# A change to a kernel

A Trainium2 kernel in Tile. Each change is traced through the code before it is run; then its result is given, and at the end why.

## The reference

~~~python
import numpy as np
import jax
import jax.numpy as jnp
def _softmax(x, axis=-1):
    return jax.nn.softmax(x, axis=axis)
def _gelu(x):
    return jax.nn.gelu(x, approximate=True)
def _silu(x):
    return jax.nn.silu(x)
def _sigmoid(x):
    return jax.nn.sigmoid(x)
def _layernorm(x, axis=-1, eps=1e-05):
    m = jnp.mean(x, axis=axis, keepdims=True)
    v = jnp.var(x, axis=axis, keepdims=True)
    return (x - m) / jnp.sqrt(v + eps)
def _scatter_add(tgt, idx, src, axis=0):
    return tgt.at[idx].add(src)
def _segment_sum(src, seg, n):
    return jax.ops.segment_sum(src, seg, n)
kernel_name = 'mk_cond_resid_d1_seqx_r4_8c6c49'
def setup_inputs(seed: int=0):
    np.random.seed(seed)
    _w = jnp.asarray
    def _rec_inputs():
        import jax
        import jax.numpy as jnp
        _rk = jax.random.key(seed)
        x = -0.0002928 + 1 * jax.random.normal(jax.random.fold_in(_rk, 1), (64, 64, 256), jnp.float32)
        _lenS = 64 - jax.random.randint(jax.random.fold_in(_rk, 7), (64,), 0, max(1, 64 // 4) + 1, jnp.int32)
        _lenS2 = 64 - jax.random.randint(jax.random.fold_in(_rk, 8), (64,), 0, max(1, 64 // 4) + 1, jnp.int32)
        cond_256 = -0.106481 + 1.03144 * jax.random.normal(jax.random.fold_in(_rk, 11), (64, 64), jnp.float32)
        return (x, cond_256)
    x, cond_256 = _rec_inputs()
    def _L0_cond_setup():
        import jax, jax.numpy as jnp
        import numpy as np
        TOP_K = 2
        EPS = 1e-06
        B, S, H, G, E, M = (2, 512, 256, 64, 8, 512)
        key = jax.random.key(seed)
        ks = jax.random.split(key, 16)
        s_h = 1.0 / np.sqrt(H)
        s_g = 1.0 / np.sqrt(G)
        s_m = 1.0 / np.sqrt(M)
        return {'x': jax.random.normal(ks[0], (B, S, H), jnp.float32), 'genre_embed': jax.random.normal(ks[1], (B, 1, G), jnp.float32), 'rms_w': jnp.ones((H,), jnp.float32), 'wg_W': jax.random.normal(ks[2], (H, E), jnp.float32) * s_h, 'wg_b': jnp.zeros((E,), jnp.float32), 'gg_W': jax.random.normal(ks[3], (G, E), jnp.float32) * s_g, 'gg_b': jnp.zeros((E,), jnp.float32), 'W1': jax.random.normal(ks[4], (E, H, M), jnp.float32) * s_h, 'b1': jnp.zeros((E, M), jnp.float32), 'W2': jax.random.normal(ks[5], (E, M, M), jnp.float32) * s_m, 'b2': jnp.zeros((E, M), jnp.float32), 'W3': jax.random.normal(ks[6], (E, M, H), jnp.float32) * s_m, 'b3': jnp.zeros((E, H), jnp.float32)}
    _L0_cond_all = _L0_cond_setup()
    _L0_cond_in = {k: v for k, v in _L0_cond_all.items() if k in ('rms_w', 'wg_W', 'wg_b', 'gg_W', 'gg_b', 'W1', 'b1', 'W2', 'b2', 'W3', 'b3')}
    del _L0_cond_all
    return {'x': x, 'cond_256': cond_256, 'L0_cond_rms_w': _L0_cond_in['rms_w'], 'L0_cond_wg_W': _L0_cond_in['wg_W'], 'L0_cond_wg_b': _L0_cond_in['wg_b'], 'L0_cond_gg_W': _L0_cond_in['gg_W'], 'L0_cond_gg_b': _L0_cond_in['gg_b'], 'L0_cond_W1': _L0_cond_in['W1'], 'L0_cond_b1': _L0_cond_in['b1'], 'L0_cond_W2': _L0_cond_in['W2'], 'L0_cond_b2': _L0_cond_in['b2'], 'L0_cond_W3': _L0_cond_in['W3'], 'L0_cond_b3': _L0_cond_in['b3']}
def reference(x, cond_256, L0_cond_rms_w, L0_cond_wg_W, L0_cond_wg_b, L0_cond_gg_W, L0_cond_gg_b, L0_cond_W1, L0_cond_b1, L0_cond_W2, L0_cond_b2, L0_cond_W3, L0_cond_b3):
    import jax
    import jax.numpy as jnp
    def _L0_cond_ref(x, genre_embed, rms_w, wg_W, wg_b, gg_W, gg_b, W1, b1, W2, b2, W3, b3):
        import jax, jax.numpy as jnp
        import numpy as np
        TOP_K = 2
        EPS = 1e-06
        E = W1.shape[0]
        var = jnp.mean(x * x, axis=-1, keepdims=True)
        xn = rms_w * (x * jax.lax.rsqrt(var + EPS))
        gate = xn @ wg_W + wg_b + (genre_embed @ gg_W + gg_b)
        gate_w = jax.nn.softmax(gate, axis=-1)
        topk_w, topk_i = jax.lax.top_k(gate_w, TOP_K)
        cw = jnp.sum(jax.nn.one_hot(topk_i, E, dtype=x.dtype) * topk_w[..., None], axis=-2)
        h1 = jax.nn.relu(jnp.einsum('bsh,ehm->bsem', x, W1) + b1)
        h2 = jax.nn.relu(jnp.einsum('bsem,emn->bsen', h1, W2) + b2)
        out_e = jnp.einsum('bsen,enh->bseh', h2, W3) + b3
        return jnp.einsum('bseh,bse->bsh', out_e, cw)
    x = x + _L0_cond_ref(x, cond_256[:, None, :], L0_cond_rms_w, L0_cond_wg_W, L0_cond_wg_b, L0_cond_gg_W, L0_cond_gg_b, L0_cond_W1, L0_cond_b1, L0_cond_W2, L0_cond_b2, L0_cond_W3, L0_cond_b3)
    return x
_drawn_inputs = setup_inputs
def setup_inputs(seed=0):
    import zlib
    import numpy as np
    out = dict(_drawn_inputs(seed))
    spreads = {'L0_cond_rms_w': (1.0, 0.2),
     'L0_cond_wg_b': (0.0, 0.1),
     'L0_cond_gg_b': (0.0, 0.1),
     'L0_cond_b1': (0.0, 0.32),
     'L0_cond_b2': (0.0, 0.1),
     'L0_cond_b3': (0.0, 0.1)}
    factors = {}
    for name, (base, spread) in spreads.items():
        noise = np.random.default_rng([zlib.crc32(name.encode()), seed]).standard_normal(out[name].shape)
        drawn = base * np.exp(spread * noise) if base else spread * noise
        out[name] = jnp.asarray(drawn.astype(out[name].dtype))
    for name, factor in factors.items():
        out[name] = (out[name] * factor).astype(out[name].dtype)
    return out
~~~

## The kernel

This version passes the check below.

~~~python
from contextlib import ExitStack
import concourse.bass as bass
import concourse.tile as tile
from concourse import mybir
from concourse.bass import ts
from concourse.masks import make_identity
from concourse._compat import with_exitstack
F32 = mybir.dt.float32
F16 = mybir.dt.float16
I32 = mybir.dt.int32
AF = mybir.ActivationFunctionType
ALU = mybir.AluOpType
AX = mybir.AxisListType
EPS = 1e-6
BIG = 3.0e38
@with_exitstack
def kernel_body(
    ctx: ExitStack,
    tc: tile.TileContext,
    x: bass.AP,
    cond: bass.AP,
    rms_w: bass.AP,
    wg_W: bass.AP,
    wg_b: bass.AP,
    gg_W: bass.AP,
    gg_b: bass.AP,
    W1: bass.AP,
    b1: bass.AP,
    W2: bass.AP,
    b2: bass.AP,
    W3: bass.AP,
    b3: bass.AP,
    out: bass.AP,
):
    nc = tc.nc
    V = nc.vector
    P = 128
    B, S, H = x.shape
    G = cond.shape[1]
    E, _, M = W1.shape
    NT = B * S
    NI = NT // P
    TPB = 4
    NG = NI // TPB
    HC = H // P
    MC = M // P
    REP = P // B
    TOPK = 2
    NA = 8
    GA = NA // TPB
    NB = NI - NA
    BT = 128
    NPAIR = NT * TOPK
    NREST = (NPAIR - TOPK * BT + E * (BT - 1)) // BT
    NSURE = (NPAIR - E * BT) // BT
    GC = 16
    NCH = TOPK * NI // GC
    xrows = x.rearrange("b s h -> (b s) h")
    orows = out.rearrange("b s h -> (b s) h")
    xr = xrows.rearrange("(p i) h -> p i h", p=P)
    our = orows.rearrange("(p i) h -> p i h", p=P)
    cwdA = tc.dram_tile([NT, E], F32, name="cwdA")
    cwdR = tc.dram_tile([NT, E], F32, name="cwdR")
    const = ctx.enter_context(tc.tile_pool(name="const", bufs=1))
    wall = ctx.enter_context(tc.tile_pool(name="wall", bufs=1))
    psum = ctx.enter_context(tc.tile_pool(name="psum", bufs=1, space=bass.MemoryType.PSUM))
    PB = [psum.tile([P, 512], F32, tag=f"pb{k}", name=f"pb{k}") for k in range(8)]
    def buf(pool, shape, name, dt=F32):
        return pool.tile(shape, dt, tag=name, name=name)
    rings = {}
    def ring(pool, shape, tag, bufs, b, dt=F32):
        if tag not in rings:
            rings[tag] = [buf(pool, shape, f"{tag}_{k}", dt) for k in range(bufs)]
        return rings[tag][b % bufs]
    rwT = const.tile([P, HC], F32, name="rwT")
    nc.scalar.dma_start(rwT, rms_w.rearrange("(c p) -> p c", p=P))
    wg_in = const.tile([P, HC, E], F32, name="wg_in")
    nc.scalar.dma_start(wg_in, wg_W.rearrange("(c p) e -> p c e", p=P))
    cond_sb = const.tile([B, G], F32, name="cond_sb")
    nc.scalar.dma_start(cond_sb, cond)
    gg_sb = const.tile([G + 2, E], F32, name="gg_sb")
    nc.scalar.dma_start(gg_sb[0:G, :], gg_W)
    nc.scalar.dma_start(gg_sb[G : G + 1, :], gg_b.unsqueeze(0))
    nc.scalar.dma_start(gg_sb[G + 1 : G + 2, :], wg_b.unsqueeze(0))
    vecs = const.tile([2 * E * MC, P], F32, name="vecs")
    b3_sb = const.tile([P, E, H], F32, name="b3_sb")
    w1a = wall.tile([P, E, HC, M], F32, name="w1a")
    w2a = wall.tile([P, E, MC, M], F32, name="w2a")
    w3a = wall.tile([P, E, MC, H], F32, name="w3a")
    big = wall.tile([P, NG - GA, TPB, H], F32, name="big")
    bigf = big.rearrange("p j k h -> p (j k h)")
    hid = wall.tile([P, 4, MC, BT], F32, name="hid")
    ident = const.tile([P, P], F32, name="ident")
    make_identity(nc, ident)
    ones = const.tile([P, P], F32, name="ones")
    nc.gpsimd.memset(ones, 1.0)
    rank = const.tile([P, E], F32, name="rank")
    nc.gpsimd.iota(rank, [[-1, E]], base=E, channel_multiplier=0, allow_small_or_imprecise_dtypes=True)
    tri = const.tile([P, P], F32, name="tri")
    nc.gpsimd.affine_select(
        out=tri, in_=ones, pattern=[[1, P]], compare_op=ALU.is_gt, fill=0.0, base=0, channel_multiplier=-1
    )
    seg = const.tile([P, E, NB], F32, name="seg")
    nc.gpsimd.memset(seg, 1.0)
    nc.gpsimd.memset(seg[:, :, 0:1], 0.0)
    segA = const.tile([P, E, NA], F32, name="segA")
    nc.gpsimd.memset(segA, 1.0)
    nc.gpsimd.memset(segA[:, :, 0:1], 0.0)
    iotx = const.tile([P, P, GC], F16, name="iotx")
    nc.gpsimd.iota(iotx, [[1, P], [0, GC]], base=0, channel_multiplier=0, allow_small_or_imprecise_dtypes=True)
    iot = const.tile([P, NREST], F32, name="iot")
    nc.gpsimd.iota(iot, [[1, NREST]], base=0, channel_multiplier=0, allow_small_or_imprecise_dtypes=True)
    OFFA = NT // 2 - 4
    assert OFFA % NI >= NA
    toka = const.tile([P, NA], F32, name="toka")
    nc.gpsimd.iota(toka, [[1, NA]], base=-OFFA, channel_multiplier=NI, allow_small_or_imprecise_dtypes=True)
    tokc = const.tile([P, NI], F32, name="tokc")
    nc.gpsimd.iota(tokc, [[1, NI]], base=-NT // 2, channel_multiplier=NI, allow_small_or_imprecise_dtypes=True)
    tokv = const.tile([P, NI], F32, name="tokv")
    tok16 = const.tile([P, NI], F16, name="tok16")
    idxA = const.tile([P, E], I32, name="idxA")
    idxR = const.tile([P, NREST], I32, name="idxR")
    ebt = const.tile([P, NREST], I32, name="ebt")
    nex = const.tile([P, 1], I32, name="nex")
    vT = const.tile([P, 2, E, MC], F32, name="vT")
    xin = [big[:, j % (NG - GA)] for j in range(NG)]
    def load_x(j):
        nc.sync.dma_start(xin[j], xr[:, ts(j, TPB), :])
    gx = ctx.enter_context(tc.tile_pool(name="gx", bufs=1))
    def t2(name, n, dt=F32):
        return buf(gx, [P, n], name, dt)
    def t3(name, n):
        return buf(gx, [P, n, E], name)
    def te(name, dt=F32):
        return buf(gx, [P, E], name, dt)
    cw8B = t3("cw8B", NI)
    warm, ggate = te("warm"), te("ggate")
    wg_sb = buf(gx, [P, HC, 32], "wg_sb")
    condT = buf(gx, [G + 2, B, REP], "condT")
    ss = t2("ss", NI)
    graw = t3("graw", NI)
    gTs = buf(gx, [P, TPB * P], "gTs")
    ohA = buf(gx, [P, P, GC], "hotA", F16)
    sqs = {"A": buf(gx, [P, H], "sqA", F16), "V": buf(gx, [P, H], "sqV", F16)}
    TB = [PB[k] for k in (0, 1, 2, 5)]
    def squares(i, eng):
        xi = xin[i // TPB][:, i % TPB, :]
        if eng == "A":
            nc.scalar.activation(sqs[eng], xi, AF.Square, accum_out=ss[:, i : i + 1])
        else:
            V.tensor_tensor_reduce(sqs[eng], xi, xi, 1.0, 0.0, ALU.mult, ALU.add, ss[:, i : i + 1])
    def turn(j, c, n, eng):
        tp, xTc = TB[n], hid[:, n].rearrange("p c t -> p (c t)")
        for k in range(TPB):
            nc.tensor.transpose(tp[:, ts(k, P)], xin[j][:, k, ts(c, P)], ident)
        if eng == "V":
            V.tensor_copy(xTc, tp)
        else:
            nc.scalar.copy(xTc, tp)
    def gates(c, bufs):
        for q, n in enumerate(bufs):
            nc.tensor.matmul(
                PB[3][32 * q : 32 * q + 32, :],
                lhsT=wg_sb[:, c, :],
                rhs=hid[:, n].rearrange("p c t -> p (c t)"),
                start=(c == 0),
                stop=(c == HC - 1),
            )
    def upright(nq):
        R = 32 * nq
        nc.scalar.copy(gTs[0:R, :], PB[3][0:R, :])
        gtp = PB[4][:, 0 : TPB * R].rearrange("p (k r) -> p k r", k=TPB)
        for k in range(TPB):
            nc.tensor.transpose(gtp[:, k], gTs[0:R, ts(k, P)], ident[0:R, 0:R])
        return gtp.rearrange("p k (q e) -> p q k e", q=nq)[:, :, :, 0:E]
    class Part:
        def __init__(self, z, i0, i1):
            self.i0, self.i1, self.n, self.z = i0, i1, i1 - i0, z
            n = self.n
            self.t = {a: t2(f"{a}{z}", n) for a in ("var", "root", "y", "t", "rstd", "m1", "m2", "top", "den", "d2")}
            self.gate, self.w = t3(f"gate{z}", n), t3(f"w{z}", n)
            self.oh, self.pr = (buf(gx, [P, TOPK, n, E], f"{a}{z}") for a in ("oh", "pr"))
            self.inc = buf(gx, [P, E, n], f"inc{z}")
            self.seg = segA if z == "A" else seg
            self.off = PB[6][:, 128 : 128 + 2 * E].rearrange("p (a e) -> p a e", a=2)
            self.cw8 = cw8B[:, i0:i1, :] if z == "B" else t3("cw8A", n)
        def over_e(self, t):
            return t.unsqueeze(2).to_broadcast([P, self.n, E])
        def over_i(self, t):
            return t.unsqueeze(1).to_broadcast([P, self.n, E])
        def norm(self):
            var, root, y, t, rstd = (self.t[a] for a in ("var", "root", "y", "t", "rstd"))
            V.tensor_scalar(var, ss[:, self.i0 : self.i1], 1.0 / H, EPS, ALU.mult, ALU.add)
            nc.scalar.activation(root, var, AF.Sqrt)
            V.reciprocal(y, root)
            V.tensor_tensor(t, var, y, ALU.mult)
            V.tensor_tensor(t, t, y, ALU.mult)
            V.tensor_scalar(t, t, -0.5, 1.5, ALU.mult, ALU.add)
            V.tensor_tensor(rstd, y, t, ALU.mult)
        def choose(self, raw):
            m1, m2, top = (self.t[a] for a in ("m1", "m2", "top"))
            gate, left, rstd = self.gate, self.pr[:, 0], self.t["rstd"]
            if raw is None:
                V.tensor_tensor(gate, graw[:, self.i0 : self.i1, :], self.over_e(rstd), ALU.mult)
            else:
                q = raw.shape[1]
                V.tensor_tensor(
                    gate.rearrange("p (q k) e -> p q k e", q=q),
                    raw,
                    self.over_e(rstd).rearrange("p (q k) e -> p q k e", q=q),
                    ALU.mult,
                )
            yield
            V.tensor_tensor(gate, gate, self.over_i(ggate), ALU.add)
            yield
            for k, (g, m) in enumerate(((gate, m1), (left, m2))):
                sc = self.oh[:, k]
                V.tensor_reduce(m, g, AX.X, ALU.max)
                yield
                if k == 0:
                    nc.gpsimd.tensor_tensor(self.w, gate, self.over_e(m1), ALU.subtract)
                V.tensor_tensor(sc, g, self.over_e(m), ALU.is_equal)
                yield
                V.tensor_tensor(sc, sc, self.over_i(rank), ALU.mult)
                yield
                V.tensor_reduce(top, sc, AX.X, ALU.max)
                yield
                V.tensor_tensor(sc, sc, self.over_e(top), ALU.is_equal)
                yield
                if k == 0:
                    V.scalar_tensor_tensor(left, sc, -BIG, gate, ALU.mult, ALU.add)
                    yield
        def count(self):
            mask = self.pr[:, 1].rearrange("p i e -> p (i e)").rearrange("p (e i) -> p e i", e=E)
            V.tensor_tensor(mask.rearrange("p e i -> p i e"), self.oh[:, 0], self.oh[:, 1], ALU.add)
            V.tensor_tensor_scan(
                self.inc.rearrange("p e i -> p (e i)"),
                self.seg.rearrange("p e i -> p (e i)"),
                mask.rearrange("p e i -> p (e i)"),
                0.0,
                ALU.mult,
                ALU.add,
            )
        def totals(self):
            cnt = self.inc[:, :, self.n - 1]
            nc.tensor.matmul(self.off[:, 0, :], lhsT=tri, rhs=cnt, start=True, stop=True)
            nc.tensor.matmul(self.off[:, 1, :], lhsT=ones, rhs=cnt, start=True, stop=True)
        def pick(self, dst, vals):
            V.tensor_tensor(self.pr, vals.unsqueeze(1).to_broadcast([P, TOPK, self.n, E]), self.oh, ALU.mult)
            with nc.allow_low_precision(reason="one term of the sum is not 0, and ranks are exact"):
                V.tensor_reduce(dst, self.pr, AX.X, ALU.add)
        def exps(self):
            d2 = self.t["d2"]
            nc.scalar.activation(self.w, self.w, AF.Exp)
            V.tensor_tensor(d2, self.t["m2"], self.t["m1"], ALU.subtract)
            nc.scalar.activation(d2, d2, AF.Exp)
        def weights(self):
            den, d2 = self.t["den"], self.t["d2"]
            V.tensor_reduce(den, self.w, AX.X, ALU.add)
            V.reciprocal(den, den)
            V.tensor_tensor(d2, d2, den, ALU.mult)
        def spread(self, cwd, cw8, i0):
            nc.gpsimd.tensor_tensor(self.cw8, self.oh[:, 0], self.over_e(self.t["den"]), ALU.mult)
            nc.gpsimd.tensor_tensor(self.w, self.oh[:, 1], self.over_e(self.t["d2"]), ALU.mult)
            nc.gpsimd.tensor_tensor(self.cw8, self.cw8, self.w, ALU.add)
            nc.gpsimd.dma_start(cwd.rearrange("(p i) e -> p i e", p=P)[:, i0 : i0 + cw8.shape[1], :], cw8)
    pA, pB = Part("A", 0, NA), Part("B", NA, NI)
    lo16A = t2("lo16A", GC, F16)
    mvA = buf(gx, [P, GC, E], "mvA", F16)
    totA = te("totA")
    sa, sb = t2("sa", NREST), t2("sb", NREST)
    def load_weights(e):
        nc.sync.dma_start(w1a[:, e], W1[e].rearrange("(c p) m -> p c m", p=P))
        nc.sync.dma_start(w2a[:, e], W2[e].rearrange("(c p) n -> p c n", p=P))
        nc.sync.dma_start(w3a[:, e], W3[e].rearrange("(c p) h -> p c h", p=P))
    fills = []
    def first_part():
        nc.scalar.activation(warm, ones[:, 0:E], AF.Sqrt)
        V.memset(wg_sb, 0.0)
        V.memset(condT[G : G + 2, :, :], 1.0)
        nc.gpsimd.memset(cw8B, 0.0)
        nc.gpsimd.dma_start(cwdA.rearrange("(p i) e -> p i e", p=P)[:, NA:NI, :], cw8B[:, NA:NI, :])
        for j in range(NG - GA):
            nc.sync.dma_start(xin[j], xr[:, ts(j, TPB), :])
        nc.sync.dma_start(vecs[0 : E * MC, :], b1.rearrange("e (c p) -> (e c) p", p=P))
        nc.sync.dma_start(vecs[E * MC : 2 * E * MC, :], b2.rearrange("e (c p) -> (e c) p", p=P))
        cps = PB[6][0:G, 0:B]
        nc.tensor.transpose(cps, cond_sb, ident[:B, :B])
        for c in range(HC):
            V.tensor_scalar(wg_sb[:, c, 0:E], wg_in[:, c, :], rwT[:, c : c + 1], None, ALU.mult)
        for q in range(REP):
            V.tensor_copy(condT[0:G, :, q], cps)
        turn(0, 0, 0, "V")
        turn(0, 1, 1, "A")
        gps = PB[6][:, 64 : 64 + E]
        nc.tensor.matmul(gps, lhsT=condT.rearrange("g b r -> g (b r)"), rhs=gg_sb, start=True, stop=True)
        for i in range(TPB):
            squares(i, "VVAA"[i])
        turn(1, 0, 2, "V")
        turn(1, 1, 3, "A")
        for i in range(TPB):
            squares(TPB + i, "VVAA"[i])
        V.tensor_copy(ggate, gps)
        gates(0, (0, 2))
        gates(1, (1, 3))
        pA.norm()
        raw = upright(GA)
        for j in range(NG - GA, NG):
            nc.sync.dma_start(xin[j], xr[:, ts(j, TPB), :])
        load_weights(0)
        load_weights(1)
        fills.append(nc.sync.dma_start(our[:, 0:NA, :], xr[:, 0:NA, :]))
        load_weights(2)
        nc.sync.dma_start(b3_sb, b3.unsqueeze(0).to_broadcast([P, E, H]))
        for e in range(3, E):
            load_weights(e)
        fills.append(nc.sync.dma_start(our[:, NA:NI, :], xr[:, NA:NI, :]))
        for q in range(4):
            turn(GA + q, 0, q, "A")
        gates(0, range(4))
        for _ in pA.choose(raw):
            pass
        pA.count()
        for q in range(2):
            turn(GA + q, 1, q, "A")
        pA.totals()
        slot = pA.gate
        V.scalar_tensor_tensor(
            slot, pA.inc.rearrange("p e i -> p i e"), -1.0, pA.over_i(pA.off[:, 0, :]), ALU.add, ALU.add
        )
        pA.pick(lo16A.rearrange("p (k i) -> p k i", k=TOPK), slot)
        V.tensor_tensor(ohA, iotx, lo16A.unsqueeze(1).to_broadcast([P, P, GC]), ALU.is_equal)
        V.tensor_tensor(
            mvA.rearrange("p (k i) e -> p k i e", k=TOPK),
            pA.oh,
            toka.unsqueeze(1).unsqueeze(3).to_broadcast([P, TOPK, NA, E]),
            ALU.mult,
        )
        V.tensor_copy(totA, pA.off[:, 1, :])
        for q in range(2, 4):
            turn(GA + q, 1, q, "A")
        gates(1, range(4))
        raw = upright(4)
        nc.scalar.copy(graw[:, NA : NA + 4 * TPB, :].rearrange("p (q k) e -> p q k e", q=4), raw)
        tabA = PB[7][:, 0:E]
        for g in range(GC):
            nc.tensor.matmul(tabA, lhsT=ohA[:, :, g], rhs=mvA[:, g, :], start=(g == 0), stop=(g == GC - 1))
        V.tensor_scalar(sa[:, 0:E], tabA, 0.0, float(NT), ALU.is_equal, ALU.mult)
        V.scalar_tensor_tensor(idxA, tabA, float(OFFA), sa[:, 0:E], ALU.add, ALU.add)
    def second_part():
        j0 = GA + 4
        for c in range(HC):
            for q in range(2):
                turn(j0 + q, c, 2 * c + q, "A")
        for c in range(HC):
            gates(c, (2 * c, 2 * c + 1))
        raw = upright(2)
        nc.scalar.copy(graw[:, j0 * TPB : NI, :].rearrange("p (q k) e -> p q k e", q=2), raw)
        vps = PB[6][:, 256 : 256 + 2 * E * MC]
        nc.tensor.transpose(vps, vecs, ident[: 2 * E * MC, : 2 * E * MC])
        pA.exps()
        V.tensor_copy(vT.rearrange("p l e c -> p (l e c)"), vps)
        pA.weights()
        pA.spread(cwdA, pA.cw8, 0)
    mms = []
    def table():
        for lo, hi, g in mms:
            nc.tensor.matmul(PB[7][:, 0:NREST], lhsT=lo, rhs=hi, start=(g == 0), stop=(g == TOPK * NI - 1))
        mms.clear()
    def rest():
        pB.norm()
        yield 1500
        for _ in pB.choose(None):
            yield 420
        pB.count()
        yield 1100
        yield None
        pB.totals()
        more, mm, nbf, endb, base, offs = (te(a) for a in ("more", "mm", "nbf", "endb", "base", "offs"))
        nb_i = te("nb_i", I32)
        V.tensor_scalar(more, totA, float(-BT), 0.0, ALU.add, ALU.max)
        V.tensor_tensor(mm, more, pB.off[:, 1, :], ALU.add)
        V.tensor_scalar(nb_i, mm, float(BT - 1), None, ALU.add)
        V.tensor_scalar(nb_i, nb_i, BT.bit_length() - 1, None, ALU.arith_shift_right)
        V.tensor_copy(nbf, nb_i)
        V.tensor_tensor_scan(endb, ones[:, 0:E], nbf, 0.0, ALU.mult, ALU.add)
        V.tensor_scalar(nex, endb[:, E - 1 : E], float(-NSURE), None, ALU.add)
        V.tensor_tensor(base, endb, nbf, ALU.subtract)
        V.tensor_scalar(base, base, float(BT), None, ALU.mult)
        V.tensor_tensor(offs, base, more, ALU.add)
        V.scalar_tensor_tensor(offs, pB.off[:, 0, :], -1.0, offs, ALU.add, ALU.add)
        yield 2200
        slot = pB.gate
        V.tensor_tensor(slot, pB.inc.rearrange("p e i -> p i e"), pB.over_i(offs), ALU.add)
        yield 500
        sl, rk, low = (buf(gx, [P, TOPK, m], a) for a, m in (("sl", NI), ("rk", NA), ("low", NA)))
        pB.pick(sl[:, :, NA:NI], slot)
        yield 1200
        pA.pick(sl[:, :, 0:NA], pA.over_i(base))
        V.tensor_copy(rk, lo16A.rearrange("p (k i) -> p k i", k=TOPK))
        V.scalar_tensor_tensor(sl[:, :, 0:NA], rk, float(-BT), sl[:, :, 0:NA], ALU.add, ALU.add)
        V.tensor_scalar(low, rk, float(BT), float(-4 * NPAIR), ALU.is_lt, ALU.mult)
        V.tensor_tensor(sl[:, :, 0:NA], sl[:, :, 0:NA], low, ALU.add)
        yield 1200
        slf = sl.rearrange("p k i -> p (k i)")
        N2 = TOPK * NI
        sli, sub = t2("sli", N2, I32), t2("sub", N2, I32)
        lo16, hi16 = t2("lo16", N2, F16), t2("hi16", N2, F16)
        V.tensor_copy(sli, slf)
        V.tensor_scalar(sub, sli, P - 1, None, ALU.bitwise_and)
        V.tensor_copy(lo16, sub)
        V.tensor_scalar(sli, sli, P.bit_length() - 1, None, ALU.arith_shift_right)
        V.tensor_copy(hi16, sli)
        yield 1000
        pB.exps()
        yield 200
        pB.weights()
        yield 800
        nc.gpsimd.tensor_copy(cw8B[:, 0:NA, :], pA.cw8)
        pB.spread(cwdR, cw8B, 0)
        ebf = t2("ebf", NREST)
        ebc = gTs[:, 0 : NREST * (E - 1)].rearrange("p (t e) -> p t e", e=E - 1)
        V.tensor_tensor(
            ebc,
            iot.unsqueeze(2).to_broadcast([P, NREST, E - 1]),
            endb[:, 0 : E - 1].unsqueeze(1).to_broadcast([P, NREST, E - 1]),
            ALU.is_ge,
        )
        yield 750
        V.tensor_reduce(ebf, ebc, AX.X, ALU.add)
        V.tensor_copy(ebt, ebf)
        yield 950
        tab = PB[7][:, 0:NREST]
        LW, HW = P * GC // 2, NREST * GC // 2
        for c in range(NCH):
            cols = slice(c * GC, (c + 1) * GC)
            b0 = (c % 2) * (LW + 2 * HW)
            ohl = bigf[:, b0 : b0 + LW].bitcast(F16).rearrange("p (r g) -> p r g", g=GC)
            ohh = bigf[:, b0 + LW : b0 + LW + HW].bitcast(F16).rearrange("p (t g) -> p t g", g=GC)
            ohv = bigf[:, b0 + LW + HW : b0 + LW + 2 * HW].bitcast(F16).rearrange("p (g t) -> p g t", g=GC)
            V.tensor_tensor(ohl, iotx, lo16[:, cols].unsqueeze(1).to_broadcast([P, P, GC]), ALU.is_equal)
            yield 1250
            V.tensor_tensor(
                ohh, iotx[:, 0:NREST, :], hi16[:, cols].unsqueeze(1).to_broadcast([P, NREST, GC]), ALU.is_equal
            )
            yield 750
            i0 = c * GC % NI
            V.tensor_tensor(
                ohv.rearrange("p g t -> p t g"),
                ohh,
                tok16[:, i0 : i0 + GC].unsqueeze(1).to_broadcast([P, NREST, GC]),
                ALU.mult,
            )
            for g in range(GC):
                mms.append((ohl[:, :, g], ohv[:, g, :], c * GC + g))
            yield 1300
        yield None
        V.tensor_scalar(sa, tab, 0.0, -1.0, ALU.is_gt, ALU.mult)
        V.scalar_tensor_tensor(sa, tab, float(NT // 2), sa, ALU.add, ALU.add)
        V.tensor_scalar(sb, tab, 0.0, float(NT), ALU.is_equal, ALU.mult)
        V.tensor_tensor(idxR, sa, sb, ALU.add)
        yield 800
    run = ctx.enter_context(tc.tile_pool(name="run", bufs=1))
    ww, xT, h1s, h2s, ex, cgs = {}, {}, {}, {}, {}, {}
    adds = []
    def index(b):
        return idxA[:, b : b + 1] if b < E else idxR[:, b - E : b - E + 1]
    def fetch(dst, src, b):
        nc.gpsimd.indirect_dma_start(
            out=dst,
            out_offset=None,
            in_=src,
            in_offset=bass.IndirectOffsetOnAxis(ap=index(b), axis=0),
            bounds_check=NT - 1,
            oob_is_err=False,
        )
    def gather(b):
        g = ring(run, [P, H], "xg", 3, b)
        fetch(g, xrows, b)
    def gather_cw(b):
        cg = cgs[b] = ring(run, [P, E], "cg", 3, b)
        fetch(cg, (cwdA if b < E else cwdR)[:, :], b)
    def transpose_x(b):
        g = rings["xg"][b % 3]
        tp = PB[4][:, 0 : HC * BT].rearrange("p (c t) -> p c t", c=HC)
        for c in range(HC):
            nc.tensor.transpose(tp[:, c, :], g[:, ts(c, P)], ident)
        xTb = ring(run, [P, HC, BT], "xTb", 2, b)
        V.tensor_copy(xTb, tp)
        xT[b] = xTb
    st1 = bigf[:, 0 : HC * M].rearrange("p (c m) -> p c m", c=HC)
    st3 = bigf[:, HC * M : HC * M + MC * H].rearrange("p (c h) -> p c h", c=MC)
    st2 = bigf[:, HC * M + MC * H :].rearrange("p (s c m) -> p s c m", s=2, c=MC)
    def stage_1(b):
        if b < E:
            ww[b] = [w1a[:, b], vT[:, :, b, :], w2a[:, b], w3a[:, b]]
            return
        loads, (e,) = nc.values_load_multi_w_load_instructions(
            ebt[0:1, b - E : b - E + 1],
            engines=[mybir.EngineType.DVE],
            min_val=0,
            max_val=E - 1,
            skip_runtime_bounds_check_because="a count of E - 1 comparisons",
        )
        for ld in loads:
            tc.keep_in_program_order(ld)
        e = ex[b] = bass.ds(e, 1)
        w1 = st1
        bb = ring(run, [P, 2, MC], "bb", 3, b)
        V.tensor_copy(w1, w1a[:, e].rearrange("p e c m -> p (e c) m"))
        V.tensor_copy(bb.unsqueeze(2), vT[:, :, e])
        ww[b] = [w1, bb, None, None]
    def stage_2(b):
        if b < E:
            return
        w2 = st2[:, b % 2]
        V.tensor_copy(w2, w2a[:, ex[b]].rearrange("p e c m -> p (e c) m"))
        ww[b][2] = w2
    def stage_3(b):
        cg = cgs.pop(b)
        bc = ring(run, [P, H], "bc", 2, b)
        if b < E:
            cw, b3e = cg[:, b : b + 1], b3_sb[:, b, :]
        else:
            e = ex.pop(b)
            w3 = st3
            V.tensor_copy(w3, w3a[:, e].rearrange("p e c m -> p (e c) m"))
            ww[b][3] = w3
            cw = ring(run, [P, 1], "cw", 3, b)
            V.tensor_copy(cw, cg[:, e])
            b3e = b3_sb[:, e].rearrange("p e h -> p (e h)")
        V.tensor_scalar(bc, b3e, cw, None, ALU.mult)
        ww[b] += [cw, bc]
    def layer1(b):
        w1, bb = ww[b][0:2]
        xTb = xT.pop(b)
        h1 = hid[:, b % 2]
        for m in range(MC):
            ph = PB[m][:, 0:BT]
            for c in range(HC):
                nc.tensor.matmul(
                    ph, lhsT=w1[:, c, ts(m, P)], rhs=xTb[:, c, :], start=(c == 0), stop=(c == HC - 1)
                )
            nc.scalar.activation(h1[:, m, :], ph, AF.Relu, bias=bb[:, 0, m : m + 1])
        h1s[b] = h1
    def layer2(b):
        _, bb, w2 = ww[b][0:3]
        h1 = h1s.pop(b)
        h2 = hid[:, 2 + b % 2]
        for n in range(MC):
            ph = PB[n][:, 0:BT]
            for m in range(MC):
                nc.tensor.matmul(
                    ph, lhsT=w2[:, m, ts(n, P)], rhs=h1[:, m, :], start=(m == 0), stop=(m == MC - 1)
                )
            nc.scalar.activation(h2[:, n, :], ph, AF.Relu, bias=bb[:, 1, n : n + 1])
        h2s[b] = h2
    def layer3(b):
        w3, cw, bc = ww.pop(b)[3:6]
        h2 = h2s.pop(b)
        y = ring(run, [P, H], "y", 2, b)
        po = PB[5][:, 0:H]
        for n in range(MC):
            nc.tensor.matmul(po, lhsT=h2[:, n, :], rhs=w3[:, n, :], start=(n == 0), stop=(n == MC - 1))
        V.scalar_tensor_tensor(y, po, cw, bc, ALU.mult, ALU.add)
        add = nc.gpsimd.indirect_dma_start(
            out=orows,
            out_offset=bass.IndirectOffsetOnAxis(ap=index(b), axis=0),
            in_=y,
            in_offset=None,
            bounds_check=NT - 1,
            oob_is_err=False,
            compute_op=ALU.add,
        )
        if b < E:
            tc.declare_no_dep(add.ins, fills[1].ins, reason="the first E tiles hold tokens of the first part alone")
        behind = [adds[-1]] if adds else [fills[0]]
        if b == E:
            behind.append(fills[1])
        for a in behind:
            tc.add_manual_dep(
                add.ins,
                a.ins.name,
                mybir.DependencyInfo(mybir.DependencyClass.Sync, mybir.DependencyReason.DATA),
                reason="a token's row is read and written back",
            )
        adds.append(add)
    def step(s, last, more=None):
        late = s + 2 == E
        if s + 2 < last and not late:
            gather(s + 2)
        if s < last:
            gather_cw(s)
            layer1(s)
        if s + 1 < last:
            transpose_x(s + 1)
            stage_1(s + 1)
        if s == last:
            layer3(s - 2)
            stage_3(s - 1)
        if 1 <= s <= last:
            layer2(s - 1)
        if more is not None:
            more()
        if s + 1 < last:
            stage_2(s + 1)
        if s >= 2 and s != last:
            layer3(s - 2)
        if 1 <= s < last:
            stage_3(s - 1)
        if late:
            gather(s + 2)
    SURE = E + NSURE
    CUT = SURE - 2
    for k in range(3):
        nc.gpsimd.memset(ring(run, [P, H], "xg", 3, k), 0.0)
        nc.gpsimd.memset(ring(run, [P, E], "cg", 3, k), 0.0)
    V.tensor_scalar(tokv, tokc, 0.0, None, ALU.is_ge)
    V.tensor_tensor(tokv, tokv, tokc, ALU.add)
    V.tensor_copy(tok16, tokv)
    with tc.manual_schedule():
        first_part()
        gather(0)
        gather(1)
        second_part()
        stage_1(0)
        transpose_x(0)
        for i in range(NA, NI):
            squares(i, "AV"[i % 2])
        other = rest()
        def routing(ns):
            while ns > 0:
                c = next(other, None)
                if c is None:
                    break
                ns -= c
        def finish():
            for c in other:
                if c is None:
                    table()
        routing(2000)
        for s in range(E - 1):
            table()
            step(s, SURE, more=lambda: routing(4600) if s < E - 2 else finish())
    ENGS = (mybir.EngineType.PE, mybir.EngineType.DVE, mybir.EngineType.Activation, mybir.EngineType.Pool)
    nextra = nc.values_load(
        nex[0:1, 0:1],
        min_val=0,
        max_val=NREST - NSURE,
        skip_runtime_bounds_check_because="the tiles behind the first E are NSURE to NREST",
    )
    for s in range(E - 1, CUT):
        if s == CUT - 1:
            tc.switch_hint({e: nextra for e in ENGS}, NREST - NSURE + 1, "tail")
        step(s, SURE)
    kept = (ww, xT, h1s, h2s, ex, cgs)
    state = [{k: list(v) if isinstance(v, list) else v for k, v in d.items()} for d in kept]
    done = list(adds)
    for k in tc.Switch(nextra, NREST - NSURE + 1, hint="tail"):
        for d, old in zip(kept, state):
            d.clear()
            d.update({b: list(v) if isinstance(v, list) else v for b, v in old.items()})
        adds[:] = done
        for s in range(CUT, SURE + k + 2):
            step(s, SURE + k)
_INS = [
    "x", "cond_256", "L0_cond_rms_w", "L0_cond_wg_W", "L0_cond_wg_b", "L0_cond_gg_W", "L0_cond_gg_b",
    "L0_cond_W1", "L0_cond_b1", "L0_cond_W2", "L0_cond_b2", "L0_cond_W3", "L0_cond_b3",
]
_OUTS = [((64, 64, 256), "float32")]
def kernel(**inputs):
    import numpy as _np
    import concourse.bacc as _bacc
    import concourse.tile as _tile
    from concourse import mybir as _mybir
    from concourse.bass_utils import run_bass_kernel_spmd as _run
    nc = _bacc.Bacc("TRN2", target_bir_lowering=False, num_devices=1)
    arrays, args = {}, []
    for name in _INS:
        a = _np.ascontiguousarray(inputs[name])
        arrays[f"in_{name}_dram"] = a
        args.append(nc.dram_tensor(f"in_{name}_dram", a.shape, _mybir.dt.from_np(a.dtype), kind="ExternalInput").ap())
    for i, (shape, dtype) in enumerate(_OUTS):
        dt = _mybir.dt.from_np(_np.dtype(dtype))
        args.append(nc.dram_tensor(f"out_{i}_dram", shape, dt, kind="ExternalOutput").ap())
    with _tile.TileContext(nc) as tc:
        kernel_body(tc, *args)
    r = _run(nc, [arrays], core_ids=[0])
    got = tuple(r.results[0][f"out_{i}_dram"] for i in range(len(_OUTS)))
    return got[0]
~~~

## The check

Each version is built for the chip and then run in the instruction-level simulator with its race detector on. The run must end, and the outputs must be finite and agree with the reference within bounds. A version can fail by a data race, a semaphore race, a deadlock, NaN or inf, wrong values, a read of memory that it has not written, or a refusal by the build. The simulator fills memory that was never written with NaN and refuses most reads of bytes that still belong to an earlier tile. Tile gives a tile its slot at its first write; tiles of one tag take their slots in the order in which the code first writes them, while other ready work may be reordered; a deadlock over slots is found when the kernel is built.

## Change 1, to the kernel above

~~~diff
--- before.py
+++ after.py
@@ -157,19 +157,19 @@
             V.tensor_copy(xTc, tp)
         else:
             nc.scalar.copy(xTc, tp)
-    def gates(c, bufs):
+    def gates(c, bufs, bank=PB[3]):
         for q, n in enumerate(bufs):
             nc.tensor.matmul(
-                PB[3][32 * q : 32 * q + 32, :],
+                bank[32 * q : 32 * q + 32, :],
                 lhsT=wg_sb[:, c, :],
                 rhs=hid[:, n].rearrange("p c t -> p (c t)"),
                 start=(c == 0),
                 stop=(c == HC - 1),
             )
-    def upright(nq):
+    def upright(nq, bank=PB[3], dst=PB[4]):
         R = 32 * nq
-        nc.scalar.copy(gTs[0:R, :], PB[3][0:R, :])
-        gtp = PB[4][:, 0 : TPB * R].rearrange("p (k r) -> p k r", k=TPB)
+        nc.scalar.copy(gTs[0:R, :], bank[0:R, :])
+        gtp = dst[:, 0 : TPB * R].rearrange("p (k r) -> p k r", k=TPB)
         for k in range(TPB):
             nc.tensor.transpose(gtp[:, k], gTs[0:R, ts(k, P)], ident[0:R, 0:R])
         return gtp.rearrange("p k (q e) -> p q k e", q=nq)[:, :, :, 0:E]
@@ -182,7 +182,7 @@
             self.oh, self.pr = (buf(gx, [P, TOPK, n, E], f"{a}{z}") for a in ("oh", "pr"))
             self.inc = buf(gx, [P, E, n], f"inc{z}")
             self.seg = segA if z == "A" else seg
-            self.off = PB[6][:, 128 : 128 + 2 * E].rearrange("p (a e) -> p a e", a=2)
+            self.off = PB[6][:, 448 : 448 + 2 * E].rearrange("p (a e) -> p a e", a=2)
             self.cw8 = cw8B[:, i0:i1, :] if z == "B" else t3("cw8A", n)
         def over_e(self, t):
             return t.unsqueeze(2).to_broadcast([P, self.n, E])
@@ -318,6 +318,8 @@
         for q in range(4):
             turn(GA + q, 0, q, "A")
         gates(0, range(4))
+        squares(NA, "A")
+        squares(NA + 1, "A")
         for _ in pA.choose(raw):
             pass
         pA.count()
@@ -339,9 +341,12 @@
         V.tensor_copy(totA, pA.off[:, 1, :])
         for q in range(2, 4):
             turn(GA + q, 1, q, "A")
+        squares(NA + 2, "A")
         gates(1, range(4))
         raw = upright(4)
         nc.scalar.copy(graw[:, NA : NA + 4 * TPB, :].rearrange("p (q k) e -> p q k e", q=4), raw)
+        squares(NA + 3, "A")
+        squares(NA + 4, "A")
         tabA = PB[7][:, 0:E]
         for g in range(GC):
             nc.tensor.matmul(tabA, lhsT=ohA[:, :, g], rhs=mvA[:, g, :], start=(g == 0), stop=(g == GC - 1))
@@ -349,19 +354,20 @@
         V.scalar_tensor_tensor(idxA, tabA, float(OFFA), sa[:, 0:E], ALU.add, ALU.add)
     def second_part():
         j0 = GA + 4
+        for i in range(NA + 8, NI - 4):
+            squares(i, "V")
         for c in range(HC):
             for q in range(2):
                 turn(j0 + q, c, 2 * c + q, "A")
         for c in range(HC):
-            gates(c, (2 * c, 2 * c + 1))
-        raw = upright(2)
+            gates(c, (2 * c, 2 * c + 1), PB[7])
+        raw = upright(2, PB[7], PB[6])
         nc.scalar.copy(graw[:, j0 * TPB : NI, :].rearrange("p (q k) e -> p q k e", q=2), raw)
-        vps = PB[6][:, 256 : 256 + 2 * E * MC]
+        vps = PB[6][:, 384 : 384 + 2 * E * MC]
         nc.tensor.transpose(vps, vecs, ident[: 2 * E * MC, : 2 * E * MC])
-        pA.exps()
         V.tensor_copy(vT.rearrange("p l e c -> p (l e c)"), vps)
-        pA.weights()
-        pA.spread(cwdA, pA.cw8, 0)
+        for i in range(NA + 5, NA + 8):
+            squares(i, "A")
     mms = []
     def table():
         for lo, hi, g in mms:
@@ -369,9 +375,13 @@
         mms.clear()
     def rest():
         pB.norm()
+        pA.exps()
         yield 1500
         for _ in pB.choose(None):
             yield 420
+        pA.weights()
+        pA.spread(cwdA, pA.cw8, 0)
+        yield 600
         pB.count()
         yield 1100
         yield None
@@ -590,7 +600,6 @@
         if s + 2 < last and not late:
             gather(s + 2)
         if s < last:
-            gather_cw(s)
             layer1(s)
         if s + 1 < last:
             transpose_x(s + 1)
@@ -610,6 +619,8 @@
             stage_3(s - 1)
         if late:
             gather(s + 2)
+        if s < last:
+            gather_cw(s)
     SURE = E + NSURE
     CUT = SURE - 2
     for k in range(3):
@@ -625,8 +636,8 @@
         second_part()
         stage_1(0)
         transpose_x(0)
-        for i in range(NA, NI):
-            squares(i, "AV"[i % 2])
+        for i in range(NI - 4, NI):
+            squares(i, "V")
         other = rest()
         def routing(ns):
             while ns > 0:
@@ -638,18 +649,21 @@
             for c in other:
                 if c is None:
                     table()
-        routing(2000)
+        routing(1)
         for s in range(E - 1):
             table()
             step(s, SURE, more=lambda: routing(4600) if s < E - 2 else finish())
     ENGS = (mybir.EngineType.PE, mybir.EngineType.DVE, mybir.EngineType.Activation, mybir.EngineType.Pool)
-    nextra = nc.values_load(
-        nex[0:1, 0:1],
-        min_val=0,
-        max_val=NREST - NSURE,
-        skip_runtime_bounds_check_because="the tiles behind the first E are NSURE to NREST",
-    )
     for s in range(E - 1, CUT):
+        if s == CUT - 2:
+            loads, (nextra,) = nc.values_load_multi_w_load_instructions(
+                nex[0:1, 0:1],
+                min_val=0,
+                max_val=NREST - NSURE,
+                skip_runtime_bounds_check_because="the tiles behind the first E are NSURE to NREST",
+            )
+            for ld in loads:
+                tc.keep_in_program_order(ld)
         if s == CUT - 1:
             tc.switch_hint({e: nextra for e in ENGS}, NREST - NSURE + 1, "tail")
         step(s, SURE)
~~~

### Trace

1. The diff, in order.
 - `gates` and `upright` gain bank arguments, defaulting to PB[3] and PB[4].
 - `self.off` moves from PB[6] columns 128:144 to 448:464.
 - In `first_part`, ACT squares are added for i = 8, 9, 10, 11, 12.
 - In `second_part`, V squares are added for `range(NA + 8, NI - 4)`. The gates go to PB[7] and the upright to PB[6]. `vps` moves to columns 384 on. ACT squares are added for 13 to 15. `pA.exps`, `pA.weights` and `pA.spread` leave.
 - In `rest`, `pA.exps` follows `pB.norm`. `pA.weights` and `pA.spread` follow the `pB.choose` loop, with a new `yield 600`.
 - In `step`, `gather_cw(s)` moves from before `layer1(s)` to the end.
 - The late squares shrink to `range(NI - 4, NI)`, and `routing(2000)` becomes `routing(1)`.
 - The load of `nextra` moves into the loop at `s == CUT - 2`.

2. Constants: NT = 64*64 = 4096, NI = 32, NG = 8, NA = 8, GA = 2, NB = 24, E = 8, M = 512, MC = 4. NPAIR = 8192. NREST = (8192 - 256 + 1016)//128 = 69. NSURE = 7168//128 = 56. SURE = 64 and CUT = 62.

3. PB[6] columns. `cps` is 0:64 and `gps` 64:72. The new upright with nq = 2 has R = 64, so 0:256. `vps` has 2*8*4 = 64 columns, 384:448. `off` is 448:464, inside 512. Is something live overwritten by the upright? `cps` feeds the `condT` copies and `gps` feeds `V.tensor_copy(ggate, gps)`, both earlier in `first_part`. `pA.off` lies outside 0:256, and `V.tensor_copy(totA, pA.off[:, 1, :])` has read its second half already. Nothing live is lost.

4. PB[7] now holds the gates of the second part, partitions 0:64, 512 fp32 columns, exactly one bank. Its earlier user is `tabA`, read by both V lines that produce `idxA` before `second_part` starts. Its later user is `table()`, whose first matmul has `start=(g == 0)`. By the Trainium skill's page on PSUM, a first matmul clears bits per bank and quadrant. q = 0 and q = 1 are in different quadrants, so the two open groups do not clear each other. Tile tracks the same-bank engine pairs. This closes.

5. Are all entries of `ss` for 8 to 31 written before `pB.norm` reads `ss[:, 8:32]`? The list is 8, 9, 10, 11, 12 in `first_part`; 16 to 27 and 13 to 15 in `second_part`; 28 to 31 before `other = rest()`. That is 24 columns, each once. The sources are `xin[2]` to `xin[7]`. `xin[6]` and `xin[7]` share slots 0 and 1 of `big`, and are reloaded in `first_part` after the turns and squares of j = 0 and 1. The one-hot writes into `bigf` come later, in `rest`. Complete.

6. `pA.exps` reads `wA`, `m1A` and `m2A`. Who rewrites them before it? `pB` has its own `wB`, `m1B` and `m2B`; `pA.pick` writes only `pr` and its `dst`. The values survive the move.

7. Now the moved `pA.spread`. It is the only writer of `cwdA` for the columns i = 0:8, through `nc.gpsimd.dma_start(cwd...[:, i0 : i0 + cw8.shape[1], :], cw8)`. The other write, in `first_part`, is `cwdA...[:, NA:NI, :]`, the zeros for i = 8 to 31. The reader is `gather_cw(b)` for b < 8, by `idxA`. Question: where does the first gather stand relative to the spread?

8. Running the generator. `routing(1)`: the first `next` runs `pB.norm` and `pA.exps` and returns 1500; ns = -1499, stop. Step s = 0: `table()` is empty; `gather(2)`, `layer1(0)`, `transpose_x(1)`, `stage_1(1)`; then `more()` = `routing(4600)`.

9. Yields of `pB.choose`: two for the gate, six for k = 0 (max, is_equal, rank, top, is_equal, left), five for k = 1, so 13, each forwarded as 420. After ten, ns = 4600 - 4200 = 400, still positive; after eleven, ns = -20, stop. Eleven of thirteen are spent, so `pA.weights` and `pA.spread` have not been emitted.

10. Step 0 continues: `stage_2(1)` returns as 1 < E, no layer3, no stage_3, `late` is false (0 + 2 is not 8). Then `if s < last: gather_cw(s)` emits `fetch(cg, cwdA, 0)`. In the text order as executed, this read of `cwdA` precedes the write by `pA.spread`, which comes in step 1's `more()` after the two remaining choose yields.

11. Could Tile still put the spread first? Tile derives dependences from the traced order: a read traced before a write is a write-after-read, so the spread waits for the gather. That keeps it from being an unordered pair, and it fixes the wrong order. Being under `tc.manual_schedule()` gives no later correction either.

12. Do the gathered rows fall in the unwritten part? `toka` is NI*p + i - OFFA with i in 0:8, and `idxA` adds OFFA back, so every valid index is 32p + i with i < 8. None of those rows is covered by the `NA:NI` zero fill. Column 0 of `idxA` is expert 0's first 128 tokens. With 1024 tokens and two choices over 8 experts, about 256 pairs land there, so the rows are real ones, not skipped as out of bounds. `cg` was preset to 0.0, but fetched rows replace that.

13. Consequence: in step 1, `stage_3(0)` takes `cw = cg[:, 0:1]` and multiplies `b3_sb` by it; `layer3(0)` in step 2 scales `po` by it. The simulator fills never-written DRAM with NaN, so `bc`, `y` and the rows added to `out` would be NaN if the run got past that read. `gather_cw(1)` comes at the end of step 1, after the spread in that step's `more()`, so only tile 0 is hit.

14. Remaining places. `gather_cw(8)` reads `cwdR`, written before `finish()` ends in step 6. `gather_cw(s)` at the end of step s precedes `stage_3(s)` in step s + 1; the ring has three slots, and slot s % 3 was last read in step s - 2. `nextra` is loaded at s = 60, used by `switch_hint` at s = 61, and 7 <= 60, so the name exists; `nex` was written in `rest`.

15. Forecast: the PSUM moves, the squares and the load move hold. The gather of tile 0's weights reads `cwdA` rows that nothing has written yet, on every schedule. The fault met first is that read of never-written memory; NaN in the output rows is its consequence.

Verdict before the run: it reads memory that it has not written, or goes out of bounds (chance of passing: 4 in 100).

### Result

The version produced NaN or inf.

~~~text
NonfiniteError: cwdA_57 has 1024 nan elements, 100% of the runs that the gather moves
~~~

## Trying a fix

Steps 9, 10 and 12 found this fault. The message's 1024 NaN elements in cwdA are one whole gather of 128 rows by 8 experts, tile 0's. The repair must trace `pA.spread` before `gather_cw(0)`; ahead of the choose loop, that no longer depends on the loop's budget.

~~~diff
--- before.py
+++ after.py
@@ -378,9 +378,9 @@
         pA.exps()
         yield 1500
-        for _ in pB.choose(None):
-            yield 420
         pA.weights()
         pA.spread(cwdA, pA.cw8, 0)
         yield 600
+        for _ in pB.choose(None):
+            yield 420
         pB.count()
         yield 1100
~~~

The first `next` inside step 0's `routing(4600)` now emits the weights and the spread, before `gather_cw(0)` is traced, so Tile makes the gather wait for the write. Ten choose yields then fit in step 0 and three remain, and `pB.count` still ends in step 1. The A tiles that the moved lines use are untouched by `pB.choose`. What is left is a fault in the PSUM moves or the load of `nextra` that the NaN hid. Chance of passing: 88 in 100.

The patched version passed the check.

The run confirms that tracing `pA.spread` ahead of `gather_cw(0)` removes the fault; it was not made on a chip. The patch cures the order and adds no wait beyond the one that the read needs. It gives up the thirteen choose yields that the change put between `pA.exps` and `pA.weights`, and the place still rests on step 0's `routing(4600)` running.

## Why change 1 failed

The deciding rule is this: a read issued before the only write of its bytes gets no data, and Tile keeps two such accesses to the same bytes in the order in which they are traced. It comes from Tile's tracking of accesses in traced order. Before the change, `second_part` issued the spread ahead of every step, so no budget could delay it past a gather.

A chip would be harmed (not run): the gather would fetch whatever `cwdA` held, and tile 0's weights would be wrong.

The trace in hindsight. Steps 7 to 10 decided it, and their counts hold.

One side claim is false. Step 14: "slot s % 3 was last read in step s - 2". For a tile below E, `cw` is a slice of `cg` kept in `ww`, and `layer3` of tile s - 3 reads it in step s - 1. That is still traced before `gather_cw(s)`, so the slot is safe.

The verdict found the fault but named another class than the result. The rows were indeed never written, but the run reported them as nan elements of `cwdA` at the gather, so it failed by NaN or inf; the message does not show the NaN in the output rows of steps 13 and 15.

Step 11's words on `tc.manual_schedule()` rest on a guess, as its body is not printed; the message settles that nothing moved the spread forward. The PSUM moves, the squares and the load of `nextra` stand unchanged in the patched version, which passed, though no run tested any of them alone.

To carry over. When a write moves into a generator drained by a time budget, count the yields up to it and compare the step that emits it with the first step that reads its bytes.
